# A change to a kernel

A Trainium2 kernel in raw Bass. Each change is traced through the code before it is run; then its result is given, and at the end why.

## The kernel

This version passes the check below. Parts that the changes do not touch are left out, as marked.

~~~python
from contextlib import ExitStack
import numpy as np
import concourse.bass as bass
from concourse import mybir
F32 = mybir.dt.float32
F16 = mybir.dt.float16
U32 = mybir.dt.uint32
I32 = mybir.dt.int32
ALU = mybir.AluOpType
ACT = mybir.ActivationFunctionType
AX = mybir.AxisListType
P = 128
B, D, L = 16, 128, 512
NH, DH = 8, 16
QUADS = NH // 2
LB = L // P
SCALE = DH ** -0.5
EPS = 1e-5
HID = [256, 512, 768, 1024, 256, 512, 768, 1024]
E = len(HID)
LAT = 256
NT = sum(HID) // P
# ... lines 23 to 35 left out
K_ID, K_M1, K_M2, K_ME, K_MO, K_PH, K_IOTA, K_COST, K_E = 0, 128, 256, 384, 385, 386, 388, 396, 428
NCONST = 460
G4 = 4
NG = B // G4
BLK = 256
# ... lines 41 to 49 left out
    def __init__(self, sem, step=1):
        self.sem, self.step, self.value, self.at = sem, step, 0, {}
    def plan(self, *key, n=1):
        self.value += self.step * n
        self.at[key] = self.value
class Clock:
    def __init__(self, eng, period, setup, apart=False):
        self.eng, self.turn, self.period, self.setup = eng, None, period, setup
        self.apart = apart
    def wait(self, tally, *key, apart=False):
        if key not in tally.at:
            assert self.turn is None and key[0] < 0
            return
        v = tally.at[key]
        if self.turn is not None:
            later = (key[0] + self.period,) + key[1:]
            v = v + self.turn * (tally.at[later] - v)
            if apart or self.apart:
                v = self.eng.to_reg(v)
                self.eng.wait_ge(self.setup.sem, self.setup.value)
        self.eng.wait_ge(tally.sem, v)
    def index(self, n):
        return n if self.turn is None else n + self.turn * self.period
# ... lines 73 to 79 left out
    rest = [kt(g(n)).reshape(P, -1) for n in ("down_w", "core_w", "up_w")]
    wall = np.ascontiguousarray(np.concatenate(w1 + w2 + rest, 1))
    col = lambda n: f(g(n)).reshape(-1, P).T
    bcol = np.ascontiguousarray(np.concatenate(
        [col(n + "b1") for n in experts] + [col("down_b")] + half_columns([col(f"e{e}_b1") for e in range(E)]), 1))
    b2 = np.zeros((P, LAT), np.float32)
    for e in range(E):
        b2[e] = f(g(f"e{e}_b2"))
    b2[E] = f(g("shared_b2"))
    rw = np.zeros((P, LB, 32), np.float32)
# ... lines 90 to 101 left out
def constants():
# ... lines 103 to 120 left out
    packed = [e + 8 * (HALVES[e] - 1) + 16 * HBASE[e] + 256 * FIRST[e] for e in range(E)]
# ... lines 122 to 128 stand in the diff
    with ExitStack() as whole:
        ps = lambda n, s, c: c.enter_context(nc.psum_tensor(n, s, F32))
        sb = lambda n, s, d=F32, c=whole: c.enter_context(nc.sbuf_tensor(n, s, d))
        sem = lambda n: whole.enter_context(nc.semaphore(n))
        keep = {
            "cst": sb("cst", [P, NCONST]), "whi": sb("whi", [P, NCOL], F16), "wlo": sb("wlo", [P, NCOL], F16),
            "gate": sb("gate", [P, 6]),
# ... lines 136 to 144 stand in the diff
                    tail, rest = parts_b[name](eng)
                    parts_a[name](eng, tail)
# ... lines 147 to 149 left out
            block.tensor(both("tensor"))
# ... lines 151 to 157 stand in the diff
    X, XA, u = keep["X"], keep["XA"], keep["u"]
    xt = [X[:, i, :] for i in range(2)]
    ct = [X[:, 2 + i, :] for i in range(2)]
    wst = [v[:, :, :].rearrange("p t q -> p (t q)")[:, 0:WCH] for v in (XA, u)]
    stacks = lambda i: [A(f"{n}{i}", [P, 2, QUADS, L], F16) for n in ("QS", "KS")] + [A(f"VT{i}", [P, LB, 2, QUADS, 32])]
# ... lines 163 to 165 left out
    qf, stats = A("qf", [P, L]), A("stats", [P, 6])
    pair.append(stacks(1))
    QS, KS, VT = zip(*pair)
# ... lines 169 to 171 left out
    mv = [A(f"mv{i}", [P, 2]) for i in range(2)]
# ... lines 173 to 175 left out
    cme = A("cme", [P, 2])
# ... lines 177 to 182 stand in the diff
    T = lambda n, step=1: Tally(sem(n), step)
    t_cst, t_gates, t_one, t_vt, t_gate = T("a_cst", 16), T("a_gates", 16), T("a_ones", 16), T("a_vt"), T("a_gate")
    t_set = [T(f"a_set{i}") for i in range(2)]
    t_x, t_c, t_wl = ([T(f"{n}_in{i}", 16) for i in range(2)] for n in ("x", "ctx", "w"))
    t_sq, t_sk = T("q_out", 16), T("k_out", 16)
# ... lines 188 to 194 stand in the diff
    t_max, t_dve, t_pool = T("dve_max"), T("dve_small"), T("pool")
    t_cst.plan("all")
    STEPS, BEHIND = 8, 8
    def pe_jobs(w):
        jobs = []
# ... lines 200 to 229 left out
                t_ring.plan(*k); t_use.plan(*k)
# ... lines 231 to 250 stand in the diff
            t_pool.plan(*k)
# ... lines 252 to 256 left out
        if 0 <= w < B:
            t_wl[w % 2].plan(w)
# ... lines 259 to 269 stand in the diff
            body(ck, w)
        with eng.Fori(0, (B - 6) // 2) as turn:
# ... lines 272 to 274 left out
        ck.turn = None
# ... lines 276 to 281 stand in the diff
            ck.wait(stored, b)
            ck.wait(t_ring, b - 2, "st", 4 * g + 3, 3)
# ... lines 284 to 291 left out
        def load_x(ck, b):
            ck.wait(t_pool, b - 2, "qf")
            sp.dma_start(xt[b % 2], x[ck.index(b)]).then_inc(t_x[b % 2].sem, 16)
        def load_ctx(ck, b):
            ck.wait(t_pool, b - 2, "kl")
            ck.wait(t_ring, b - 2, "vt", 1)
            sp.dma_start(ct[b % 2], ctx_kv[ck.index(b)]).then_inc(t_c[b % 2].sem, 16)
        def load_weights(ck, n):
# ... lines 300 to 306 stand in the diff
                load_ctx(ck, 0)
                for dst, src in ((gate[:, 0:1], gx.partition_broadcast(P)),
                                 (gate[:, 1:2], gf.partition_broadcast(P)), (gate[:, 2:3], gamma.partition_broadcast(P))):
                    sp.dma_start(dst, src).then_inc(t_gates.sem, 16)
# ... lines 311 to 328 left out
            if b < B:
                for side in ((0, 1) if w < 0 else (1, 0)):
                    scr, parts, t_, last = ((sq, qhl, t_sq, "ql"), (sk, khl, t_sk, "kl"))[side]
                    ck.wait(t_pool, b, last)
                    sp.dma_start(scr[ck.index(b)].rearrange("t p q -> p t q"), parts[b % 2][:, :, :]).then_inc(t_.sem, 16)
# ... lines 334 to 353 stand in the diff
        def ring_free(ck, key):
# ... lines 355 to 413 left out
    def scalar(act, tail):
# ... lines 415 to 421 left out
        def body(ck, w):
# ... lines 423 to 425 left out
            for kind, b, *rest in pe_jobs(w):
# ... lines 427 to 448 left out
                if kind == "st":
# ... lines 450 to 453 left out
                    if row:
                        max_row(ck, *row)
                        row = None
                elif kind == "m":
# ... lines 458 to 463 left out
                    row = b, g
# ... lines 465 to 470 left out
            if row:
                max_row(ck, *row)
# ... lines 473 to 478 stand in the diff
                ck.wait(t_x[b % 2], b)
                dve.bn_stats(stats[:, :], xt[i]).then_inc(t_dve.sem, 1)
# ... lines 481 to 486 stand in the diff
                dve.reciprocal(rc[:, :], dc[:, :]).then_inc(t_dve.sem, 1)
        def body(ck, w):
            todo = dve_small(w)
# ... lines 490 to 493 left out
            if 0 <= w < B:
# ... lines 495 to 507 stand in the diff
            pool.memset(VT[i][:, :, :, :, :], 1.0).then_inc(t_vt.sem, 1)
        pool.wait_ge(t_cst.sem, 16)
        def job(ck, b, what):
            i = b % 2
            done = lambda ins: ins.then_inc(t_pool.sem, 1)
# ... lines 513 to 520 left out
            elif what == "num":
                ck.wait(t_pool, b, "nb")
                done(pool.tensor_tensor(tn[:, :], tn[:, :], ao[i][:, :], ALU.add))
            elif what == "att":
# ... lines 525 to 530 stand in the diff
            elif what == "veps":
                done(pool.tensor_scalar(v[:, 1:2], m[:, 1:2], EPS, None, ALU.add))
# ... lines 533 to 559 left out
        def body(ck, w):
# ... lines 561 to 563 left out
            if w < 0:
                pool.wait_ge(t_gate.sem, 1)
                pool.tensor_tensor(gate[:, 5:6], gate[:, 3:4], gate[:, 2:3], ALU.mult).then_inc(t_gate.sem, 1)
# ... lines 567 to 572 stand in the diff
    def free_early(eng):
        eng.wait_ge(t_ring.sem, t_ring.at[B - 2, "st", 7, 3])
        eng.wait_ge(t_pv.sem, t_pv.at[B - 2, 7])
        eng.wait_ge(t_sq.sem, t_sq.value)
        eng.wait_ge(t_sk.sem, t_sk.value)
    def free_products(eng):
        eng.wait_ge(t_pv.sem, t_pv.value)
        eng.wait_ge(t_use.sem, t_use.value)
        eng.wait_ge(t_ev.sem, t_ev.value)
    def free_hosts(eng):
        eng.wait_ge(t_pool.sem, t_pool.at[B - 2, "wlo"])
        eng.wait_ge(t_ring.sem, t_ring.at[B - 1, "vt", 1])
    def free_all(eng):
# ... lines 586 to 597 stand in the diff
    X, XA, u = keep["X"], keep["XA"], keep["u"]
    gsc = nc.dram_tensor("g_rows", [DUMP + BLK, 2 * LAT], F16, kind="Internal").ap()
    ysc = nc.dram_tensor("y_rows", [NJ * BLK, LAT], F32, kind="Internal").ap()
    xbs = nc.dram_tensor("xb_rows", [B, P, L], F32, kind="Internal").ap()
    uh, ul = A("uh", [P, LB, L], F16), A("ul", [P, LB, L], F16)
# ... lines 603 to 609 stand in the diff
    gf_, gh, gl = A("gf", [P, 2, L]), A("gh", [P, 2, L], F16), A("gl", [P, 2, L], F16)
    lg, pe_, pp, t8, t8i = A("lg", [P, G4, E]), A("pexp", [P, G4, E]), A("pp", [P, G4, E]), A("top", [P, G4, 8]), A("topi", [P, G4, 8], U32)
    red = A("red", [P, 8, G4])
# ... lines 613 to 618 left out
    rk, pk, slf = A("rk", [P, G4, E]), A("pk", [P, 2, G4, E]), A("slf", [P, NG, 2, G4])
# ... lines 620 to 628 left out
    ti = tmp[1].bitcast(I32)[:, NJ * E:NJ * (E + 6)].rearrange("p (n j) -> p n j", n=6)
# ... lines 630 to 641 stand in the diff
    ah, al = ([uv[:, (2 * k + i) * 1024:(2 * k + i + 1) * 1024].rearrange("p (n q) -> p n q", n=4) for i in range(2)] for k in range(2))
    af = [flat(X)[:, i * 1024:(i + 1) * 1024].rearrange("p (n q) -> p n q", n=4) for i in range(2)]
# ... lines 644 to 646 left out
    Y = [ps(f"Y{i}", [P, G4, LAT], c) for i in range(2)]
    EH = [ps(f"EH{i}", [P, 2, L], c) for i in range(2)]
    H = [EH[i // 2][:, i % 2, :] for i in range(4)]
# ... lines 650 to 656 stand in the diff
    t_pe, t_act, t_dve, t_pool = T("f_pe"), T("f_act"), T("f_dve"), T("f_pool")
    t_sc = [T(f"scatter_out{i}", 16) for i in range(2)]
# ... lines 659 to 664 left out
    R_ = lambda names: [("r", n) for n in names]
    route_a = ["psum", "prcp", "pp"] + [f"max{t}" for t in range(G4)] + [f"idx{t}" for t in range(G4)] + \
              ["tif", "m1", "m2", "ms", "dz", "cs", "ca"]
    route_b = ["rk", "p1", "p2", "sl", "su"]
    route_c = ["e1", "g1", "g2", "G1", "G2", "G"]
    tables = ["nf", "nz", "ni", "nb", "H", "c1", "c2", "c3", "ex", "dx", "A", "M1", "r1", "M2", "r2", "pki", "D", "valid",
# ... lines 671 to 714 stand in the diff
    bank = lambda *o: H[place[o] % 4]
# ... lines 716 to 733 left out
    for what in PLACES:
# ... lines 735 to 764 left out
    t_z, t_zd, t_zp = T("f_z"), T("f_zd"), T("f_zp")
    def wait(eng, tally, *key):
        if key in tally.at:
# ... lines 768 to 788 stand in the diff
                             (lp[:, :], coreb.partition_broadcast(P)),
                             (rbb[:, :, :], rb.unsqueeze(0).broadcast_to([G4, E]).partition_broadcast(P))):
                sp.dma_start(dst, src).then_inc(t_in.sem, 16)
        def rest():
# ... lines 793 to 807 stand in the diff
            sp.wait_ge(t_zd.sem, 9)
# ... lines 809 to 813 left out
# ... lines 814 to 821 stand in the diff
                    wait(sp, t_pe, "E", j - 4, "h", 1)
                sp.dma_start_transpose(gT[j % 4], gsc[bass.ds(at, BLK), :]).then_inc(t_gt[j % 4].sem, 16)
            for j in range(3):
                load(j)
            sp.wait_ge(t_xs.sem, t_xs.value)
# ... lines 827 to 846 left out
    def tensor(pe):
        def three(dst, wc, mh, ml, first, last, swap=False, skip=False):
# ... lines 849 to 852 left out
        def bias_products(lo, hi):
            for n in range(lo, hi, 4):
                for k, (g_, w_, q) in enumerate((g_, w_, q) for g_, w_ in ((gbh, whi), (gbl, whi), (gbh, wlo)) for q in range(4)):
                    wc = slice(C_W2 + (n + q) * LAT, C_W2 + (n + q + 1) * LAT)
                    m = pe.matmul(Y[0][32 * q:32 * q + 32, 0, :], g_[:, n + q, :], w_[:, wc],
                                  start=(n == 0 and k < 4), stop=(n == NT - 4 and k >= 8))
            return m
        def bank_free(o):
            n = place[o] - 4
            if n >= 0:
# ... lines 863 to 871 left out
                else:
                    wait(pe, t_act, q, name, i)
        def do(r, name, i):
            if (r, name, i) in place:
                bank_free((r, name, i))
# ... lines 877 to 886 stand in the diff
                    m = pe.matmul(dst[32 * k:32 * k + 32, :], rws[:, k, :], uf[:, k, :], start=True, stop=True)
            elif name == "lt":
                wait(pe, t_act, r, "lg", 0)
# ... lines 890 to 898 left out
            elif name == "a":
                if i == 0:
                    for k in range(2):
                        wait(pe, t_pool, r, "gh", k)
                        wait(pe, t_dve, r, "gl", k)
                for k in range(2):
                    c0 = C_W1 + (FIRST[E] + i) * LAT + k * P
                    m = three(dst, slice(c0, c0 + P), gh[:, k, :], gl[:, k, :], k == 0, k == 1)
# ... lines 907 to 914 stand in the diff
# ... lines 915 to 954 left out
        def hidden(j, v):
            wait(pe, t_gt[j % 4], j)
            g = gT[j % 4]
            for n in range(2):
# ... lines 959 to 964 left out
                for s in range(2):
                    tile = 2 * n + s
                    dst = EH[j % 2][:, n, s * BLK:(s + 1) * BLK]
# ... lines 968 to 971 left out
        def output(j, v):
# ... lines 973 to 987 left out
            m.then_inc(t_pe.sem, 1)
# ... lines 989 to 1011 stand in the diff
            at = {}
# ... lines 1013 to 1047 left out
    def scalar(act):
# ... lines 1049 to 1094 left out
        def before_17():
            ends["early"](act)
            act.wait_ge(t_in.sem, t_in.value)
            act.activation(gb[:, :], bc[:, 0:NT], ACT.Gelu).then_inc(t_z.sem, 1)
        def columns(j):
            v = act.value_load(bo[0:1, j:j + 1], min_val=0, max_val=8 * (sum(HALVES) - 1))
            if j >= 2:
# ... lines 1102 to 1123 stand in the diff
            columns(0)
            for j in range(NJ):
                for n in range(2):
                    wait(act, t_pe, "E", j, "h", n)
# ... lines 1128 to 1145 left out
    def vector(dve):
# ... lines 1147 to 1152 left out
        def route(r, what):
# ... lines 1154 to 1164 left out
            if what == "lsub":
# ... lines 1166 to 1172 stand in the diff
                return dve.reciprocal(R(2), R(1))
# ... lines 1174 to 1203 left out
                return dve.tensor_tensor(rk[:, :, :], bank(r, "rk", 0)[:, 0:G4 * E].rearrange("p (t e) -> p t e", e=E),
                                         k2(K2_BASE).unsqueeze(1).broadcast_to([P, G4, E]), ALU.add)
# ... lines 1206 to 1237 left out
                return dve.tensor_copy(nf[:, :], bank(r, "tot", 0)[:, 0:E])
# ... lines 1239 to 1336 left out
        def do(r, name, i):
            if name == "ul":
                wait(dve, t_act, r, "uT", i)
                wait(dve, t_act, r, "uh", i)
                wait(dve, t_pe, r - 1, "h", 1)
                m = dve.tensor_tensor(ul[:, i, :], uf[:, i, :], uh[:, i, :], ALU.subtract)
            elif name == "gl":
                wait(dve, t_act, r, "h", i)
                wait(dve, t_pool, r, "gh", i)
                m = dve.tensor_tensor(gl[:, i, :], gf_[:, i, :], gh[:, i, :], ALU.subtract)
            elif name == "gul":
                wait(dve, t_act, r, "guh", i)
                m = dve.tensor_tensor(gul[:, i, :], uf[:, i, :], guh[:, i, :], ALU.subtract)
            elif name == "sal":
# ... lines 1351 to 1362 stand in the diff
                m = dve.scalar_tensor_tensor(out=xb[r % 2][:, i, :], in0=bank(r, "core", i), scalar=gate[:, 4:5],
                                             in1=xb[r % 2][:, i, :], op0=ALU.mult, op1=ALU.add)
            elif name == "r":
                m = route(r, i)
# ... lines 1367 to 1374 stand in the diff
            dve.tensor_tensor(rbb[:, :, :], rbb[:, :, :], cst[:, K_COST:K_COST + G4 * E].rearrange("p (t e) -> p t e", t=G4),
                              ALU.subtract).then_inc(t_zd.sem, 1)
        def before_17():
            dve.wait_ge(t_zd.sem, 3)
# ... lines 1379 to 1388 left out
        def rest():
            ends["products"](dve)
            dve.memset(Gp[:, :, :], 0.0).then_inc(t_zd.sem, 1)
            dve.wait_ge(t_zd.sem, 4)
            dve.memset(Gp[:, :, E:E + 1], 1.0).then_inc(t_zd.sem, 1)
            dve.tensor_copy(ident16, ident).then_inc(t_zd.sem, 1)
# ... lines 1395 to 1412 stand in the diff
            for j in range(NJ + 1):
# ... lines 1414 to 1504 left out
    def gpsimd(pool):
        cast = lambda dst, src, by=1.0: pool.tensor_scalar(dst, src, by, 1.0, ALU.mult, ALU.mult)
        base = cst[:, K_E:K_E + G4 * E]
        def do(r, name, i):
            if name == "sc":
                wait(pool, t_act, r, "row", i)
                wait(pool, t_dve, r, "r", "su")
                for k in range(2):
                    pool.indirect_dma_start(out=gsc[:, :], out_offset=bass.IndirectOffsetOnAxis(ap=slots[:, r, k, i:i + 1], axis=0),
                                            in_=rows[i % 2][:, :], in_offset=None).then_inc(t_sc[i % 2].sem, 16)
                return
            if name == "gh":
                wait(pool, t_act, r, "h", i)
                wait(pool, t_pe, r - 1, "rt", G4 - 1)
                m = cast(gh[:, i, :], gf_[:, i, :])
            elif name == "sah":
                wait(pool, t_act, r, "a", i)
                wait(pool, t_pe, r - 1, "y", i)
# ... lines 1523 to 1566 stand in the diff
                    wait(pool, t_act, "E", j, n)
                    if j >= 2:
                        wait(pool, t_pe, "E", j - 2, "y")
# ... lines 1570 to 1573 left out
            for g in range(NG):
                for i, t in enumerate(C_GROUPS[g]):
                    if g >= 1:
                        wait(pool, t_dve, "C", g - 1, "y2", i)
                    for k in range(2):
# ... lines 1579 to 1590 stand in the diff
    from concourse.bass_utils import run_bass_kernel_spmd
    nc = bacc.Bacc("TRN2", target_bir_lowering=False, num_devices=1)
    wall, bcol, b2, rw = pack(inputs)
# ... lines 1594 to 1606 left out
~~~

## The check

Each version is built for the chip and then run in the instruction-level simulator with its race detector on. The run must end, and the outputs must be finite and agree with the reference within bounds. A version can fail by a data race, a semaphore race, a deadlock, NaN or inf, wrong values, a read of memory that it has not written, or a refusal by the build. The simulator fills memory that was never written with NaN and refuses most reads of bytes that still belong to an earlier tile.

## Change 1, to the kernel above

~~~diff
--- before.py
+++ after.py
@@ -122,7 +122,8 @@
     d[:, K2_PACK:K2_PACK + E] = np.diff([0] + packed)
     return c
 def program(nc, x, ctx_kv, gx, gf, gamma, wall, bcol, b2, rw, rb, upb, coreb, const, ones, out):
-    att = nc.dram_tensor("att_scratch", [B, P, L], F32, kind="Internal").ap()
+    x1s = nc.dram_tensor("x1_rows", [B, P, L], F32, kind="Internal").ap()
+    us = nc.dram_tensor("u_rows", [B, P, L], F32, kind="Internal").ap()
     sq = nc.dram_tensor("q_scratch", [B, 2, P, L], F16, kind="Internal").ap()
     sk = nc.dram_tensor("k_scratch", [B, 2, P, L], F16, kind="Internal").ap()
     sd = nc.dram_tensor("den_scratch", [B, 2, NH, L], F32, kind="Internal").ap()
@@ -136,9 +137,9 @@
             "X": sb("X", [P, G4, L]), "XA": sb("XA", [P, G4, L]), "u": sb("u", [P, G4, L]),
         }
         with ExitStack() as c:
-            parts_a, ends = attention(nc, c, keep, sb, ps, sem, x, ctx_kv, gx, gf, gamma, wall, const, ones, att, sq, sk, sd)
+            parts_a, ends = attention(nc, c, keep, sb, ps, sem, x, ctx_kv, gx, gf, gamma, wall, const, ones, x1s, us, sq, sk, sd)
         with ExitStack() as c:
-            parts_b = ffn(nc, c, keep, sb, ps, sem, ends, x, att, bcol, b2, rw, rb, upb, coreb, const, out)
+            parts_b = ffn(nc, c, keep, sb, ps, sem, ends, x1s, us, bcol, b2, rw, rb, upb, coreb, const, out)
             block = c.enter_context(nc.Block())
             def both(name):
                 def run(eng):
@@ -151,7 +152,7 @@
             block.scalar(both("scalar"))
             block.vector(both("vector"))
             block.gpsimd(both("gpsimd"))
-def attention(nc, c, keep, sb, ps, sem, x, ctx_kv, gx, gf, gamma, wall, const, ones, att, sq, sk, sd):
+def attention(nc, c, keep, sb, ps, sem, x, ctx_kv, gx, gf, gamma, wall, const, ones, x1s, us, sq, sk, sd):
     cst, whi, wlo, gate = keep["cst"], keep["whi"], keep["wlo"], keep["gate"]
     ident = cst[:, K_ID:K_ID + P]
     A = lambda n, s, d=F32: sb(n, s, d, c)
@@ -177,6 +178,7 @@
     dc, rc = A("dc", [P, NH * L // P]), A("rc", [P, NH * L // P])
     rd = A("rd", [P, L])
     ao = [A(f"ao{i}", [P, L]) for i in range(2)]
+    xr, statx, mvx, lnx = A("xr", [P, L]), A("statx", [P, 6]), A("mvx", [P, 2]), A("lnx", [P, 4])
     nat = [ps(f"nat{i}", [P, 2, L], c) for i in range(2)]
     ring = [ps(f"ring{i}", [P, L], c) for i in range(3)]
     pv = ps("pv", [P, L], c)
@@ -188,7 +190,7 @@
     t_stk = [T(f"stack_in{g}", 16) for g in range(2)]
     t_m = [T(f"max_row_in{g}", 16) for g in range(2)]
     t_ds, t_dc, t_rs, t_rb = T("den_out", 16), T("den_in", 16), T("recip_out", 16), T("recip_in", 16)
-    t_st = T("att_out", 16)
+    t_st, t_xr, t_us = T("x1_out", 16), T("x_again", 16), T("u_out", 16)
     t_nat, t_ring, t_pv = T("pe_nat"), T("pe_ring"), T("pe_pv")
     t_use, t_ev = T("act_ring"), T("act_evac")
     t_wh = T("act_whi")
@@ -231,20 +233,23 @@
     place = {k: n for n, k in enumerate(ring_keys)}
     def dve_small(w):
         return ([(w + 1, "stats"), (w + 1, "aggr")] if w + 1 < B else []) + \
-               ([(w - 2, "recip")] if w >= 2 else [])
+               ([(w - 3, "xstats"), (w - 3, "xaggr")] if w >= 3 else []) + \
+               ([(w - 2, "recip")] if 2 <= w < B + 2 else [])
     def pool_jobs(w):
         jobs = []
         if w + 1 < B:
             keys, queries = ("kh", "kl"), ("negm", "veps", "rstd", "rs", "qf", "qh", "ql")
             jobs += [(w + 1, n) for n in (queries + keys if w < 0 else keys + queries)]
-        if w >= 2:
+        if w >= 3:
+            jobs += [(w - 3, n) for n in ("xnegm", "xveps", "xrstd", "u")]
+        if 2 <= w < B + 2:
             jobs += [(w - 2, n) for n in ("na", "nb", "num")]
         if 0 <= w < B:
             jobs += [(w, "wlo")]
-        if w >= 2:
-            jobs += [(w - 2, "att")]
+        if 2 <= w < B + 2:
+            jobs += [(w - 2, "att"), (w - 2, "x1")]
         return jobs
-    for w in range(-1, B + 2):
+    for w in range(-1, B + 3):
         for k in dve_small(w):
             t_dve.plan(*k)
         for k in pool_jobs(w):
@@ -259,11 +264,13 @@
             t_wh.plan(w)
             for g in range(2):
                 t_m[g].plan(w)
-        if w >= 2:
+        if 2 <= w < B + 2:
             t_ds.plan(w - 2, n=2)
             t_rb.plan(w - 2)
-            for t_ in (t_dc, t_rs, t_st):
+            for t_ in (t_dc, t_rs, t_st, t_xr):
                 t_.plan(w - 2)
+        if w >= 3:
+            t_us.plan(w - 3)
     def over_windows(eng, body, tail, apart=False):
         ck = Clock(eng, 2, t_cst, apart)
         for w in range(-1, 4):
@@ -276,6 +283,7 @@
         for w in range(B - 2, B + 2):
             tail.get(w, lambda: None)()
             body(ck, w)
+    late = {}
     def sync(sp, tail):
         def stack(ck, b, g, side):
             scr, dst, parts, stored = ((sq, QS[b % 2], (0, 1, 0), t_sq), (sk, KS[b % 2], (0, 0, 1), t_sk))[side]
@@ -300,7 +308,7 @@
             ck.wait(t_pool, n - 2, "wlo")
             sp.dma_start(wst[n % 2], wall[:, bass.ds(ck.index(n) * WCH, WCH)]).then_inc(t_wl[n % 2].sem, 16)
         def body(ck, w):
-            b, t = w + 1, w - 2
+            b, t, s = w + 1, w - 2, w - 3
             if w < 0:
                 load_x(ck, 0)
                 sp.dma_start(cst[:, :], const[:, 0:NCONST]).then_inc(t_cst.sem, 16)
@@ -334,20 +342,29 @@
                 stack(ck, b, 0, 0 if w < 0 else 1)
                 stack(ck, b, 0, 1 if w < 0 else 0)
             tail.get((w, "loads"), lambda: None)()
+            if s >= 0:
+                ck.wait(t_pool, s, "u")
+                sp.dma_start(us[ck.index(s)], xr[:, :]).then_inc(t_us.sem, 16)
             if t >= 0:
                 ck.wait(t_dve, t, "recip")
                 sp.dma_start(sd[ck.index(t), 1].rearrange("h (s q) -> (h s) q", s=P // NH), rc[:, :]).then_inc(t_rs.sem, 16)
+                ck.wait(t_us, t - 1)
+                sp.dma_start(xr[:, :], x[ck.index(t)]).then_inc(t_xr.sem, 16)
                 ck.wait(t_rs, t)
                 ck.wait(t_pool, t - 1, "att")
                 sp.dma_start(rd[:, :], sd[ck.index(t), 1].unsqueeze(1).broadcast_to([NH, DH, L])).then_inc(t_rb.sem, 16)
-                ck.wait(t_pool, t, "att")
-                sp.dma_start(att[ck.index(t)], ao[t % 2][:, :]).then_inc(t_st.sem, 16)
+                ck.wait(t_pool, t, "x1")
+                sp.dma_start(x1s[ck.index(t)], ao[t % 2][:, :]).then_inc(t_st.sem, 16)
             if b < B:
                 stack(ck, b, 1, 1)
                 stack(ck, b, 1, 0)
             if w < 0:
                 row_of_ones(0)
                 row_of_ones(1)
+        def last_u():
+            sp.wait_ge(t_pool.sem, t_pool.at[B - 1, "u"])
+            sp.dma_start(us[B - 1], xr[:, :]).then_inc(t_us.sem, 16)
+        late["sync"] = last_u
         over_windows(sp, body, tail, apart=True)
     def tensor(pe, tail):
         pe.wait_ge(t_cst.sem, 16)
@@ -473,6 +490,7 @@
         over_windows(act, body, tail)
     def vector(dve, tail):
         dve.memset(KS[0][:, :, :, :], 0.0).then_inc(t_set[0].sem, 1)
+        PLACED = {1: ("stats",), 2: ("aggr",), 5: ("xstats",), 6: ("xaggr",), 9: ("recip",)}
         def small(ck, b, what):
             i = b % 2
             if what == "stats":
@@ -481,6 +499,13 @@
             elif what == "aggr":
                 ck.wait(t_dve, b, "stats", apart=True)
                 dve.bn_aggr(mv[i][:, :], stats[:, :]).then_inc(t_dve.sem, 1)
+            elif what == "xstats":
+                ck.wait(t_pool, b, "x1")
+                dve.bn_stats(statx[:, :], ao[i][:, :]).then_inc(t_dve.sem, 1)
+            elif what == "xaggr":
+                ck.wait(t_dve, b, "xstats", apart=True)
+                ck.wait(t_pool, b - 1, "xveps", apart=True)
+                dve.bn_aggr(mvx[:, :], statx[:, :]).then_inc(t_dve.sem, 1)
             else:
                 ck.wait(t_dc, b)
                 ck.wait(t_rs, b - 1)
@@ -495,13 +520,17 @@
                 for k in range(16):
                     ck.wait(t_nat, w, k)
                     dve.tensor_reduce(mx[:, 2 * k:2 * k + 2], nat[k % 2][:, :, :], AX.X, ALU.max).then_inc(t_max.sem, 1)
-                    if todo and (k in (1, 2) and todo[0][1] != "recip" or k == 9):
+                    if todo and (todo[0][1] in PLACED.get(k, ())):
                         small(ck, *todo.pop(0))
             for job in todo:
                 small(ck, *job)
             if w < 0:
                 dve.memset(KS[1][:, :, :, :], 0.0).then_inc(t_set[1].sem, 1)
                 dve.memset(QS[1][:, :, :, :], 0.0).then_inc(t_set[1].sem, 1)
+        def last_stats():
+            for what in ("xstats", "xaggr"):
+                small(Clock(dve, 2, t_cst), B - 1, what)
+        late["vector"] = last_stats
         over_windows(dve, body, tail)
     def gpsimd(pool, tail):
         for i in range(2):
@@ -525,6 +554,21 @@
                 ck.wait(t_rb, b)
                 ck.wait(t_pool, b, "num")
                 done(pool.tensor_tensor(ao[i][:, :], tn[:, :], rd[:, :], ALU.mult))
+            elif what == "x1":
+                ck.wait(t_xr, b)
+                ck.wait(t_pool, b, "att")
+                done(pool.tensor_tensor(ao[i][:, :], ao[i][:, :], xr[:, :], ALU.add))
+            elif what == "xnegm":
+                ck.wait(t_dve, b, "xaggr")
+                done(pool.tensor_scalar(lnx[:, 0:1], mvx[:, 0:1], -1.0, None, ALU.mult))
+            elif what == "xveps":
+                done(pool.tensor_scalar(lnx[:, 1:2], mvx[:, 1:2], EPS, None, ALU.add))
+            elif what == "xrstd":
+                ck.wait(t_pool, b, "xveps")
+                done(pool.tensor_tensor(lnx[:, 2:3], lnx[:, 1:2], cst[:, K_PH:K_PH + 1], ALU.pow))
+            elif what == "u":
+                ck.wait(t_pool, b, "xrstd")
+                done(pool.tensor_scalar(xr[:, :], ao[i][:, :], lnx[:, 0:1], lnx[:, 2:3], ALU.add, ALU.mult))
             elif what == "negm":
                 ck.wait(t_dve, b, "aggr")
                 done(pool.tensor_scalar(v[:, 0:1], m[:, 0:1], -1.0, None, ALU.mult))
@@ -567,6 +611,10 @@
                 pool.wait_ge(t_gate.sem, 2)
                 pool.tensor_scalar(cme[:, 0:2], cst[:, K_ME:K_ME + 2], gate[:, 5:6], None, ALU.mult).then_inc(t_gate.sem, 1)
                 pool.wait_ge(t_gate.sem, 3)
+        def last_norm():
+            for what in ("xnegm", "xveps", "xrstd", "u"):
+                job(Clock(pool, 2, t_cst), B - 1, what)
+        late["gpsimd"] = last_norm
         over_windows(pool, body, tail, apart=True)
     def free_stacks(eng):
         eng.wait_ge(t_ring.sem, t_ring.at[B - 2, "st", 7, 3])
@@ -586,12 +634,13 @@
         eng.wait_ge(t_st.sem, t_st.value)
     def stored(eng, b):
         eng.wait_ge(t_st.sem, t_st.at[b,])
+        eng.wait_ge(t_us.sem, t_us.at[b,])
     def scores_read(eng):
         eng.wait_ge(t_max.sem, t_max.value)
     return ({"sync": sync, "tensor": tensor, "scalar": scalar, "vector": vector, "gpsimd": gpsimd},
             {"stacks": free_stacks, "early": free_early, "products": free_products, "hosts": free_hosts, "all": free_all,
-             "stored": stored, "scores": scores_read})
-def ffn(nc, c, keep, sb, ps, sem, ends, x, att, bcol, b2, rw, rb, upb, coreb, const, out):
+             "stored": stored, "scores": scores_read, "late": late})
+def ffn(nc, c, keep, sb, ps, sem, ends, x1s, us, bcol, b2, rw, rb, upb, coreb, const, out):
     cst, whi, wlo, gate = keep["cst"], keep["whi"], keep["wlo"], keep["gate"]
     ident = cst[:, K_ID:K_ID + P]
     A = lambda n, s, d=F32: sb(n, s, d, c)
@@ -603,7 +652,6 @@
     bc, b2s, rws = A("bc", [P, NTS + 2]), A("b2s", [P, LAT]), A("rws", [P, LB, 32])
     rbb, tb, lp = A("rbb", [P, G4, E]), A("tb", [P, L]), A("lp", [P, L])
     gb, zs, Z = A("gb", [P, NT]), A("zs", [P, LAT]), A("Z", [P, LAT])
-    st, mv, lnv = A("st4", [P, G4, 6]), A("mv4", [P, G4, 2]), A("ln4", [P, 2, G4])
     uf = A("uf", [P, LB, L])
     gbs = XA[:, :, :].rearrange("p t q -> p (t q)").bitcast(F16)
     gbh, gbl = (gbs[:, k * NT * 32:(k + 1) * NT * 32].rearrange("p (n c) -> p n c", c=32) for k in range(2))
@@ -630,12 +678,12 @@
     sah = [b2s[:, :].bitcast(F16), A("sah1", [P, L], F16)[:, :]]
     sal = [A(f"sal{i}", [P, L], F16)[:, :] for i in range(2)]
     rows = [A(f"rows{i}", [P, 2 * LAT], F16) for i in range(2)]
-    acc = A("acc", [P, B, LAT])
     guh, gul = A("guh", [P, LB, L], F16), A("gul", [P, LB, L], F16)
     XB = A("XB", [P, G4, L])
     ysb = [A(f"ysb{i}", [P, 2, LAT]) for i in range(2)]
+    acc = A("acc", [P, B, LAT])
     sa = [y[:, :, :].rearrange("p a c -> p (a c)") for y in ysb]
-    xb = [X, XB]
+    xb, ub = [X, XB], [u, XA]
     flat = lambda v: v[:, :, :].rearrange("p a c -> p (a c)")
     gT = [flat(XA).bitcast(F16)[:, i * 1024:(i + 1) * 1024].rearrange("p (k q) -> p k q", k=4) for i in range(4)]
     uv = flat(u).bitcast(F16)
@@ -650,7 +698,7 @@
     RT = [Y[1][:, 2 * i:2 * i + 2, :].rearrange("p t q -> p (t q)").bitcast(F16) for i in range(2)]
     EY = [Y[1][:, 2 * i:2 * i + 2, :] for i in range(2)]
     T = lambda n, step=1: Tally(sem(n), step)
-    t_in, t_xx, t_xs = T("f_in", 16), T("f_x", 16), T("f_xb_out", 16)
+    t_in, t_xx, t_uu, t_xs = T("f_in", 16), T("f_x", 16), T("f_u", 16), T("f_xb_out", 16)
     t_in.plan("all", n=6)
     t_in2 = T("f_in2", 16)
     t_in2.plan("all", n=2)
@@ -671,44 +719,36 @@
               "e", "h", "t", "f", "b", "sub", "ro0", "ro1", "ro2", "ro", "wo0", "wo", "bo0", "bo", "flag"]
     four = lambda name: [(name, k) for k in range(4)]
     def seq(engine, r):
-        cur = lambda ops: [(r, *o) for o in ops if r >= 0]
-        nxt = lambda ops: [(r + 1, *o) for o in ops if r + 1 < NG]
+        cur = lambda ops: [(r, *o) for o in ops if r < NG]
+        old = lambda ops: [(r - 1, *o) for o in ops if r > 0]
         if engine == "pe":
-            return cur([("a", 0), ("a", 1), ("core", 0), ("rt", 0), ("rt", 1), ("rk", 0)]) + \
-                (cur([("tot", 0)]) if r == NG - 1 else []) + \
-                cur([("core", 1)]) + nxt(four("uT")) + cur([("core", 2)]) + nxt([("lg", 0)]) + \
-                cur([("rt", 2), ("rt", 3), ("gt", 0), ("y", 0), ("y", 1)]) + nxt([("lt", 0)]) + cur([("core", 3)]) + nxt([("h", 0), ("h", 1)])
+            return cur(four("uT")) + old([("core", 0), ("core", 1)]) + cur([("lg", 0), ("h", 0), ("lt", 0), ("h", 1)]) + \
+                old([("core", 2), ("core", 3)]) + cur([("a", 0), ("a", 1), ("rk", 0)]) + \
+                (cur([("tot", 0)]) if r == NG - 1 else []) + cur(four("rt")[:2] + [("gt", 0)] + four("rt")[2:] + [("y", 0), ("y", 1)])
         if engine == "act":
-            return cur([("a", 0), ("a", 1), ("row", 0), ("row", 1)]) + nxt([(n, k) for k in range(LB) for n in ("uT", "uh")]) + \
-                nxt([("lg", 0)]) + cur([("row", 2), ("row", 3), ("gt", 0), ("acc", 0), ("acc", 1)]) + \
-                nxt(four("gu") + four("guh")) + nxt([("h", 0), ("h", 1)])
+            return cur([(n, k) for k in range(LB) for n in ("uT", "uh")] + [("lg", 0)] + four("gu") + [("h", 0), ("h", 1)]) + \
+                cur([("a", 0), ("a", 1), ("row", 0), ("row", 1), ("gt", 0)] + four("guh") + [("row", 2), ("row", 3), ("acc", 0), ("acc", 1)])
         if engine == "dve":
-            return cur(R_(route_a)) + cur([("sal", 0), ("sal", 1)]) + cur(R_(route_b)) + \
-                (cur(R_(tables)) if r == NG - 1 else []) + cur([("core", 0)]) + cur(R_(route_c)) + \
-                nxt(four("stats") + four("aggr")) + cur([("core", 1)]) + nxt(four("ul")) + cur([("core", 2)]) + \
-                nxt(R_(["lred", "lb", "lmx", "lsub"])) + cur([("core", 3)]) + nxt(four("gul")) + nxt([("gl", 0), ("gl", 1)])
-        return nxt(four("x1")) + cur([("sah", 0), ("sah", 1), ("e2", 0)]) + \
-            nxt([("negm", 0), ("rstd", 0), ("rstd", 1)] + four("u")) + cur(four("sc")) + nxt(four("xb")) + \
-            nxt(four("pexp")) + nxt([("gh", 0), ("gh", 1)])
+            return cur(four("ul")) + old([("core", 0), ("core", 1)]) + cur(R_(["lred", "lb", "lmx", "lsub"])) + \
+                cur(R_(route_a)) + cur([("gl", 0), ("gl", 1)]) + old([("core", 2), ("core", 3)]) + cur(R_(route_b)) + \
+                (cur(R_(tables[:2])) if r == NG - 1 else []) + cur(R_(route_c)) + cur([("sal", 0), ("sal", 1)]) + cur(four("gul")) + \
+                (cur(R_(tables[2:])) if r == NG - 1 else [])
+        return cur([("pexp", 0), ("gh", 0), ("gh", 1), ("e2", 0)] + four("xb") + [("sah", 0), ("sah", 1)] + four("sc"))
     ENGINES = (("pe", t_pe), ("act", t_act), ("dve", t_dve), ("pool", t_pool))
-    first_part = {"act": (["uT", "uh"], ["lg", "gu", "guh", "h"]), "dve": (["stats", "aggr"], ["ul", "r", "gul", "gl"]),
-                  "pool": (["x1", "negm", "rstd", "u"], ["pexp", "gh", "xb"]), "pe": (["uT"], ["lg", "lt", "h"])}
-    first = {n: [o for names in first_part[n] for o in seq(n, -1) if o[1] in names] for n, _ in ENGINES}
-    first["act"] = [o for o in first["act"] if o[1] not in ("gu", "guh")] + [o for o in first["act"] if o[1] in ("gu", "guh")]
-    first["dve"] = [o for o in first["dve"] if o[1] != "gul"] + [o for o in first["dve"] if o[1] == "gul"]
-    first["pool"] = [o for o in first["pool"] if o[1] != "xb"] + [o for o in first["pool"] if o[1] == "xb"]
+    BODIES = range(NG + 1)
     for name, tally in ENGINES:
-        for o in first[name] + [o for r in range(NG) for o in seq(name, r)]:
+        for o in [o for r in BODIES for o in seq(name, r)]:
             if o[1] != "sc":
                 tally.plan(*o)
     for r in range(NG):
-        t_xx.plan(r, n=2)
+        t_xx.plan(r)
+        t_uu.plan(r)
         for t in range(G4):
             t_sc[t % 2].plan(r, t, n=2)
         if r < NG - 1:
             t_xs.plan(r, n=G4)
     ring = []
-    for o in first["pe"] + [o for r in range(NG) for o in seq("pe", r)]:
+    for o in [o for r in BODIES for o in seq("pe", r)]:
         if o[1] in ("uT", "lg", "lt", "h", "a", "gt", "core", "rk", "tot"):
             ring.append(o)
     place = {o: n for n, o in enumerate(ring)}
@@ -768,21 +808,21 @@
             eng.wait_ge(tally.sem, tally.at[key])
         else:
             assert key[0] in (-1, NG) or key[0] == "C" and key[1] < 0, key
-    def pick(name, *names):
-        return [o for o in first[name] if o[1] in names]
     def sync(sp):
-        def loads(r):
-            for t in range(G4):
-                wait(sp, t_pool, r - 1, "x1", t)
+        def load_u(r):
+            ends["stored"](sp, (r + 1) * G4 - 1)
+            if r >= 2:
+                wait(sp, t_pe, r - 2, "uT", LB - 1)
+            sp.dma_start(ub[r % 2][:, :, :], us[r * G4:(r + 1) * G4].rearrange("t p q -> p t q")).then_inc(t_uu.sem, 16)
+        def load_x(r):
+            ends["stored"](sp, (r + 1) * G4 - 1)
             if r >= 2:
                 wait(sp, t_xs, r - 2)
-            rows_ = slice(r * G4, (r + 1) * G4)
-            sp.dma_start(xb[r % 2][:, :, :], x[rows_].rearrange("t p q -> p t q")).then_inc(t_xx.sem, 16)
-            sp.dma_start(XA[:, :, :], att[rows_].rearrange("t p q -> p t q")).then_inc(t_xx.sem, 16)
+            sp.dma_start(xb[r % 2][:, :, :], x1s[r * G4:(r + 1) * G4].rearrange("t p q -> p t q")).then_inc(t_xx.sem, 16)
         def in_15():
             ends["hosts"](sp)
-            ends["stored"](sp, G4 - 1)
-            loads(0)
+            load_u(0)
+            load_x(0)
         def before_16():
             ends["stacks"](sp)
             for dst, src in ((bc[:, :], bcol[:, 0:NTS + 2]), (b2s[:, :], b2), (rws[:, :, :], rw), (tb[:, :], upb.partition_broadcast(P)),
@@ -793,15 +833,19 @@
             ends["products"](sp)
             sp.dma_start(cs2[:, :], const[:, NCONST:NCONST + NCONST2]).then_inc(t_in2.sem, 16)
             sp.dma_start(tabs[:, :], bcol[:, NTS + 2:NTS + 2 + 8 * sum(HALVES)]).then_inc(t_in2.sem, 16)
+            load_x(1)
             sp.wait_ge(t_z.sem, 4)
-            ends["all"](sp)
-            for r in range(NG):
-                if r + 1 < NG:
-                    loads(r + 1)
-                if r < NG - 1:
-                    for t in range(G4):
-                        wait(sp, t_dve, r, "core", t)
-                        sp.dma_start(xbs[r * G4 + t], xb[r % 2][:, t, :]).then_inc(t_xs.sem, 16)
+            load_u(1)
+            load_u(2)
+            ends["late"]["sync"]()
+            for r in range(NG - 1):
+                if r == 1:
+                    load_u(3)
+                if r >= 1:
+                    load_x(r + 1)
+                for t in range(G4):
+                    wait(sp, t_dve, r, "core", t)
+                    sp.dma_start(xbs[r * G4 + t], xb[r % 2][:, t, :]).then_inc(t_xs.sem, 16)
             zeros = zrow.unsqueeze(1).broadcast_to([P, 2, 2 * LAT])
             blocks = lambda d: d.rearrange("(a p) c -> p a c", p=P)
             wait(sp, t_dve, NG - 1, "r", "nz")
@@ -814,8 +858,7 @@
             for i in range(2):
                 sp.wait_ge(t_sc[i].sem, t_sc[i].value)
             sp.wait_ge(t_zr.sem, 16 * (E + 1))
-            for t in range(G4):
-                wait(sp, t_pool, NG - 1, "x1", t)
+            wait(sp, t_pe, NG - 1, "uT", LB - 1)
             def load(j):
                 at = sp.value_load(ro[0:1, j:j + 1], min_val=0, max_val=DUMP)
                 if j >= 4:
@@ -877,10 +920,9 @@
                 dst = bank(r, name, i)
             if name == "uT":
                 if i == 0:
-                    for t in range(G4):
-                        wait(pe, t_pool, r, "u", t)
+                    wait(pe, t_uu, r)
                 for t in range(G4):
-                    m = pe.transpose(dst[:, t * P:t * P + P], u[:, t, i * P:i * P + P], ident)
+                    m = pe.transpose(dst[:, t * P:t * P + P], ub[r % 2][:, t, i * P:i * P + P], ident)
             elif name == "lg":
                 for k in range(LB):
                     wait(pe, t_act, r, "uT", k)
@@ -907,8 +949,10 @@
             elif name == "rt":
                 if i >= 2:
                     wait(pe, t_act, r, "row", i - 2)
+                elif r >= 1:
+                    wait(pe, t_act, r - 1, "row", i + 2)
                 else:
-                    wait(pe, t_act, r - 1, "row", i + 2)
+                    pe.wait_ge(t_z.sem, 7)
                 for n, g_ in enumerate((gh, gl)):
                     for k in range(2):
                         c0 = (2 * n + k) * P
@@ -989,23 +1033,22 @@
         def rest():
             ends["scores"](pe)
             ends["products"](pe)
-            for o in pick("pe", "uT"):
+            for o in seq("pe", 0):
+                if o[1] == "rk":
+                    pe.wait_ge(t_z.sem, 5)
+                    pe.matmul(Y[1][:, 0, :], cst[:, K_M1:K_M1 + P], zs[:, :], start=True, stop=False)
+                    pe.matmul(Y[1][:, 0, :], cst[:, K_M2:K_M2 + P], b2s[:, :], start=False, stop=True).then_inc(t_z.sem, 1)
+                    pe.wait_ge(t_in2.sem, t_in2.value)
+                    pe.wait_ge(t_zd.sem, 6)
                 do(*o)
-            pe.wait_ge(t_z.sem, 3)
-            bias_products(0, 12)
-            for o in pick("pe", "lg"):
-                do(*o)
-            bias_products(12, 24)
-            for o in pick("pe", "lt", "h"):
-                do(*o)
-            bias_products(24, NT).then_inc(t_z.sem, 1)
-            pe.wait_ge(t_z.sem, 5)
-            pe.matmul(Y[1][:, 0, :], cst[:, K_M1:K_M1 + P], zs[:, :], start=True, stop=False)
-            pe.matmul(Y[1][:, 0, :], cst[:, K_M2:K_M2 + P], b2s[:, :], start=False, stop=True).then_inc(t_z.sem, 1)
-            pe.wait_ge(t_z.sem, 7)
-            pe.wait_ge(t_zd.sem, 6)
-            pe.wait_ge(t_in2.sem, t_in2.value)
-            for r in range(NG):
+                if o[1:] == ("uT", LB - 1):
+                    pe.wait_ge(t_z.sem, 3)
+                    bias_products(0, 12)
+                elif o[1:] == ("h", 0):
+                    bias_products(12, 24)
+                elif o[1:] == ("h", 1):
+                    bias_products(24, NT).then_inc(t_z.sem, 1)
+            for r in BODIES[1:]:
                 for o in seq("pe", r):
                     do(*o)
             wait(pe, t_dve, NG - 1, "r", "wo")
@@ -1102,22 +1145,20 @@
                 wait(act, t_act, "E", j - 2, 1)
             act.copy(bcur[:, j % 2, :], tabs[:, bass.ds(v, 8)]).then_inc(t_bc.sem, 1)
         def rest():
-            for o in pick("act", "uT", "uh"):
-                do(*o)
-            act.wait_ge(t_zp.sem, 1)
-            ends["products"](act)
-            for o in pick("act", "lg", "h"):
-                do(*o)
-            act.wait_ge(t_z.sem, 4)
-            act.copy(zs[:, :], Y[0][:, 0, :]).then_inc(t_z.sem, 1)
-            act.wait_ge(t_z.sem, 6)
-            act.copy(Z[:, :], Y[1][:, 0, :]).then_inc(t_z.sem, 1)
-            ends["all"](act)
-            for o in pick("act", "gu", "guh"):
-                do(*o)
-            for r in range(NG):
+            for r in BODIES:
                 for o in seq("act", r):
+                    if o == (0, "lg", 0):
+                        act.wait_ge(t_zp.sem, 1)
+                        ends["products"](act)
+                    elif o == (0, "acc", 0):
+                        ends["all"](act)
                     do(*o)
+                    if o == (0, "h", 1):
+                        act.wait_ge(t_z.sem, 4)
+                        act.copy(zs[:, :], Y[0][:, 0, :]).then_inc(t_z.sem, 1)
+                    elif o == (0, "a", 1):
+                        act.wait_ge(t_z.sem, 6)
+                        act.copy(Z[:, :], Y[1][:, 0, :]).then_inc(t_z.sem, 1)
             wait(act, t_dve, NG - 1, "r", "bo")
             act.wait_ge(t_in2.sem, t_in2.value)
             act.wait_ge(t_xs.sem, t_xs.value)
@@ -1166,7 +1207,7 @@
                 own("lmx")
                 return dve.tensor_tensor(lg[:, :, :], lg[:, :, :], wide(R(0)), ALU.subtract)
             if what == "psum":
-                wait(dve, t_pool, r, "pexp", G4 - 1)
+                wait(dve, t_pool, r, "pexp", 0)
                 return dve.tensor_reduce(R(1), pe_[:, :, :], AX.X, ALU.add)
             if what == "prcp":
                 own("psum")
@@ -1351,12 +1392,6 @@
                 wait(dve, t_pool, r, "sah", i)
                 m = dve.scalar_tensor_tensor(out=sal[i], in0=sa[i], scalar=0.1, in1=sah[i],
                                              op0=ALU.mult, op1=ALU.subtract)
-            elif name == "stats":
-                wait(dve, t_pool, r, "x1", i)
-                m = dve.bn_stats(st[:, i, :], xb[r % 2][:, i, :])
-            elif name == "aggr":
-                wait(dve, t_dve, r, "stats", i)
-                m = dve.bn_aggr(mv[:, i, :], st[:, i, :])
             elif name == "core":
                 wait(dve, t_pe, r, "core", i)
                 wait(dve, t_pool, r, "xb", i)
@@ -1367,8 +1402,6 @@
             m.then_inc(t_dve.sem, 1)
         def before_16():
             ends["stacks"](dve)
-            for o in pick("dve", "stats", "aggr"):
-                do(*o)
             dve.memset(gbh[:, :, :], 0.0).then_inc(t_zd.sem, 1)
             dve.memset(gbl[:, :, :], 0.0).then_inc(t_zd.sem, 1)
             dve.wait_ge(t_in.sem, t_in.value)
@@ -1395,18 +1428,16 @@
             dve.memset(carry[:, 0, :], 0.0).then_inc(t_zd.sem, 1)
             dve.memset(hc[:, :, :], 0.0).then_inc(t_zd.sem, 1)
             dve.wait_ge(t_zd.sem, 8)
-            for o in pick("dve", "ul", "r", "gl"):
-                do(*o)
-            ends["all"](dve)
-            for o in pick("dve", "gul"):
-                do(*o)
             dve.wait_ge(t_in2.sem, t_in2.value)
-            for r in range(NG):
+            for r in BODIES:
                 if r == 1:
-                    dve.wait_ge(t_z.sem, 7)
                     dve.memset(zrow, 0.0).then_inc(t_zd.sem, 1)
                 for o in seq("dve", r):
+                    if o == (0, "gl", 0):
+                        ends["late"]["vector"]()
                     do(*o)
+                if r == 0:
+                    dve.wait_ge(t_z.sem, 7)
             wait(dve, t_dve, NG - 1, "r", "flag")
             dve.memset(ysb[1][:, :, :], 0.0).then_inc(t_zd.sem, 1)
             dve.wait_ge(t_zd.sem, 10)
@@ -1523,44 +1554,29 @@
                 m = cast(sah[i], sa[i], 0.1)
             elif name == "pexp":
                 wait(pool, t_dve, r, "r", "lsub")
-                m = pool.tensor_tensor(pe_[:, i, :], base[:, 0:E], lg[:, i, :], ALU.pow)
+                m = pool.tensor_tensor(pe_[:, :, :], base.rearrange("p (t e) -> p t e", t=G4), lg[:, :, :], ALU.pow)
             elif name == "e2":
                 wait(pool, t_dve, r, "r", "dz")
                 m = pool.tensor_tensor(red[:, 4, :], base[:, 0:G4], red[:, 3, :], ALU.pow)
             elif name == "xb":
-                wait(pool, t_pool, r, "u", i)
+                wait(pool, t_xx, r)
                 if r == 0 and i == 0:
                     pool.wait_ge(t_zp.sem, 2)
                 m = pool.tensor_tensor(xb[r % 2][:, i, :], xb[r % 2][:, i, :], tb[:, :], ALU.add)
-            elif name == "x1":
-                wait(pool, t_xx, r)
-                m = pool.tensor_tensor(xb[r % 2][:, i, :], xb[r % 2][:, i, :], XA[:, i, :], ALU.add)
-            elif name == "negm":
-                wait(pool, t_dve, r, "aggr", G4 - 1)
-                m = pool.tensor_scalar(lnv[:, 0, :], mv[:, :, 0], -1.0, 1.0, ALU.mult, ALU.mult)
-            elif name == "rstd" and i == 0:
-                m = pool.tensor_scalar(lnv[:, 1, :], mv[:, :, 1], EPS, None, ALU.add)
-            elif name == "rstd":
-                wait(pool, t_pool, r, "rstd", 0)
-                m = pool.tensor_tensor(lnv[:, 1, :], lnv[:, 1, :], cst[:, K_PH:K_PH + 1].broadcast_to([P, G4]), ALU.pow)
-            elif name == "u":
-                wait(pool, t_pool, r, "rstd", 1)
-                wait(pool, t_pe, r - 1, "uT", LB - 1)
-                m = pool.tensor_scalar(u[:, i, :], xb[r % 2][:, i, :], lnv[:, 0, i:i + 1], lnv[:, 1, i:i + 1], ALU.add, ALU.mult)
             m.then_inc(t_pool.sem, 1)
         def before_att_14():
-            for o in pick("pool", "x1", "negm", "rstd", "u"):
-                do(*o)
             pool.wait_ge(t_in.sem, t_in.value)
             pool.tensor_tensor(tb[:, :], tb[:, :], lp[:, :], ALU.add).then_inc(t_zp.sem, 1)
             pool.wait_ge(t_zp.sem, 1)
             pool.tensor_scalar(tb[:, :], tb[:, :], gate[:, 4:5], 1.0, ALU.mult, ALU.mult).then_inc(t_zp.sem, 1)
         def rest():
-            for o in pick("pool", "xb"):
-                do(*o)
-            ends["all"](pool)
-            for r in range(NG):
+            ends["products"](pool)
+            for r in BODIES:
                 for o in seq("pool", r):
+                    if o == (0, "e2", 0):
+                        ends["late"]["gpsimd"]()
+                    elif o == (0, "sah", 0):
+                        pool.wait_ge(t_z.sem, 6)
                     do(*o)
             for j in range(NJ):
                 for n in range(2):
@@ -1579,12 +1595,7 @@
                         pool.indirect_dma_start(out=yg[i][:, k * LAT:(k + 1) * LAT], out_offset=None, in_=ysc[:, :],
                                                 in_offset=bass.IndirectOffsetOnAxis(ap=places[:, t // G4, k, t % G4:t % G4 + 1], axis=0)
                                                 ).then_inc(t_yg[i].sem, 16)
-        def before_att_15():
-            pool.wait_ge(t_zp.sem, 2)
-            ends["products"](pool)
-            for o in pick("pool", "pexp", "gh"):
-                do(*o)
-        return {(B - 2, "att"): before_att_14, (B - 1, "att"): before_att_15}, rest
+        return {(B - 2, "att"): before_att_14}, rest
     return {"sync": sync, "tensor": tensor, "scalar": scalar, "vector": vector, "gpsimd": gpsimd}
 def kernel(**inputs):
     import concourse.bacc as bacc
~~~

### Trace

1. Hunks in order.
 - `program`: DRAM `att` is replaced by `x1s` and `us`, and the signatures follow.
 - `attention`: new SBUF `xr` [128,512] F32, `statx`, `mvx`, `lnx`; new tallies `t_xr`, `t_us`.
 - `dve_small`/`pool_jobs`: jobs for w-3, guards `w < B + 2`, and planning to window B+2.
 - `sync`: stores u, loads x again, stores x1, and adds `last_u`.
 - `vector`/`gpsimd`: `xstats`, `xaggr`, `x1`, `xnegm`, `xveps`, `xrstd`, `u`, then `last_stats` and `last_norm`.
 - `stored` gains a `t_us` wait.
 - `ffn`: `st4`, `mv4`, `ln4` go; `acc` moves after `ysb`; `ub = [u, XA]`; new sequences; new first-body schedule; `ends["all"]` is removed on sync, dve and pool.

2. Tally period. The unrolled windows are -1..3, the loop runs (16-6)//2 = 5 trips of two windows (4..13), then B-2..B+1 = 14..17. Jobs at w-3 reach b = 14 in window 17, and b = 15 is planned at w = 18, outside the body. The three `late` functions issue it: `xstats`, `xaggr`; four pool jobs; the last u store. `Clock(dve, 2, t_cst)` has turn None, so absolute values serve. In window 18 `pool_jobs` gives only the four w-3 jobs and `dve_small` the two, so planned order equals issued order.

3. Steady loop, even window 4: t = 2, s = 1. Do the keys used with `turn` have successors? `(b-1,"xveps")` for b = 1 is key (0,"xveps"), and +2 exists. For b = 0 the key is absent, turn None, key[0] = -1, so the assertion passes. `t_us` at (t-1): t = 0 gives -1, legal.

4. Does `xr` stay ordered? Window w on sync: wait u(s), store xr, wait `t_us`(t-1) = s, load x(t), then `x1`(t) waits `t_xr`. Pool `x1`(t) reads xr, and `u`(t) in the next window writes xr after `xaggr`(t), which needs `x1`(t). Store s = t-1 completes before the load. Closed.

5. Does `ao[t%2]` survive? `x1` writes it in place; DMA `x1s` reads it. `u`(t) in window t+3 reads it while the DMA only reads. The next write of that slot is `na`/`nb` or ACT evacuation for t+2, at window t+4. The `t_st` waits are on left-out lines. `u`(t) precedes `att`(t+2) in pool order. The only printed writer of `ao` is `att` and x1, with `num` reading ao as an input, so another writer exists for `nb`/evac. In window t+4, pool's `na`/`nb` for t+2 come after window t+3's `u`(t), and before them pool's `num`(t+1) has waited for `nb`(t+1), whose count also covers `u`(t). The `xstats`(t) reader on DVE finished before `u`(t) through `xaggr`→`xnegm`. Closed as far as the printed lines go.

6. `lnx`, `mvx`. `xnegm` writes lnx col 0 while `u`(b-1) may be unfinished? `xnegm`(b) waits only `xaggr`(b), which waits `x1`(b), issued after `u`(b-1) on pool. Pool count reaching `x1`(b) implies the u increment too. `xaggr`(b) overwrites mvx after waiting `xveps`(b-1). `u` waits `xrstd`, whose count includes `xnegm`. `statx`: `xstats`(b) after `x1`(b), after `u`(b-1), after `xaggr`(b-1). Closed.

7. Deadlock inside a window. Pool in window w: queries/keys, u(s), na, nb, num, wlo, att(t), x1(t). DVE at k = 5, 6 runs `xstats`(s), needing `x1`(s) from window w-1. Sync issues the s store before recip's wait, placed at k = 9. Pool u(s) waits for `xaggr` at k = 6, not behind anything of t. DVE todo order is stats, aggr, xstats, xaggr, recip, all ascending in k; in window 15 (no stats) xstats pops at k = 5. In windows 16, 17 the leftovers run. Sync waits u(s) after "loads"; pool's qf and ql for b come before u(s), while sync's stack-1 copies follow. PE's natural scores of w depend on stacks of w, loaded in w-1. No cycle is visible.

8. `late` order. Pool `last_norm` is issued at (0,"e2",0), DVE `last_stats` before (0,"gl",0), sync `last_u` after `load_u(2)`. For body 0 pool runs pexp, gh 0, gh 1, then late, then e2. DVE: route_a runs, including "dz", before late stats, then `gl`. Pool's gh needs ACT h, not gl. Late pool waits `xaggr`(15), issued by DVE after route_a, which needs pexp, already issued. Fine. Sync: `load_x(1)` waits `stored`(7), `load_u(2)` waits stored(11), both t_us values from the windows. `load_u(2)` also waits PE uT(0,3). `load_u(3)` at r = 1 needs stored(15) after `last_u`. Closed.

9. Sync's wait `t_z >= 4` before `load_u(1)` into XA. XA holds gbh/gbl used by `bias_products`. PE issues the last group after h 1, incrementing t_z to 4. PE h 1 stands behind PE lt, which needs ACT lg: "h" in PE needs uh and ul; does it need sync? t_in2 is loaded before; `load_x(1)` writes XB with stored(7). No dependency on load_u(1). XB is a ffn tensor; which attention bytes lie under it is settled by `products` or by a left-out placement. The old code waited `ends["all"]` on sync before `loads(1)`, which wrote XB and XA. Now `load_x(1)` follows stacks, products, hosts and stored(7), without `ends["all"]`.

10. Space under XB: attention must keep live during late work `xr`, `statx`, `mvx`, `lnx`, `ao`, `tn`, `rd`, `dc`, `rc`. These are allocated in attention's context after QS/KS/VT etc., with ao and xr near its end. The ffn list moved `acc` after `ysb`, so `acc` (16*256*4 = 16 KiB) falls at the list's end, over these late buffers. ACT waits `ends["all"]` before (0,"acc",0), which matches that intent. XB, ysb and rows then slide 16 KiB lower; removing st4/mv4/ln4 slides them 160 bytes more. Does `ends["all"]` itself cover u(15)? Its printed tail is `t_st` value; the other lines are left out. If it includes `t_pool.value`, it covers u(15), but not the final t_us store that reads `xr`.

11. Does the final `us[15]` DMA out of `xr` race with `acc`? ACT's acc(0) waits `ends["all"]`; the printed `free_all` is unchanged and has `t_st` but its middle lines are not shown and cannot mention the new `t_us`. Does xr lie under acc? Attention after xr allocates only `statx`, `mvx`, `lnx`: 24+8+16 bytes, padded little. So xr is near the attention top; ffn's `acc` is last in the shown order, followed by whatever else. Whether acc body 0 (t 0..1 or group 0, first 4 KiB) covers xr depends on totals not formable here. The acc body of r = 3 needs uT(3), hence load_u(3), which waits stored(15) with t_us, and that of r = 2 needs load_x(2), which SP issues after it; acc of r = 0, 1 do not. Yet acc(0) waits PE y(0), which follows a and rt, which need gl, which DVE issues after late stats; the u store then takes some 2 µs after pool's u. Nothing in the printed code orders the store's read with acc(0) and acc(1), but overlap is unproved.

12. Other removed waits. zs/Z order: ACT lg waits `t_zp >= 1` and products; pool in `rest` waits products. Z: PE `t_z >= 5`, ACT copy Z after `a 1` waits 6, increments to 7. PE issues the M1/M2 matmuls into Y[1] bank before rk; ring order places them after a 0, a 1. ACT's a 1 needs PE a 1, done. PE's first `rt` waits t_z 7 as RT aliases Y[1]. Pool waits t_z 6 before sah, since `sah[0]` aliases b2s, read by the M2 matmul. DVE's `sal` waits sah; gul aliases nothing shown. Closed.

13. zrow: DVE formerly waited t_z 7 first; now it waits at the end of body 0. Counts on t_zd, 8 then 9, unchanged. `ub[0]` = u: PE uT(r) two bodies on waits uT(r-2) at load. In the final phase gT over XA waits uT(NG-1); ah/al over u follow later. PE's uT(3) reads XA, uT(2) reads u. Closed.

14. xb race: `xb` writes X after `t_xx`, core adds later; load_x(2) waits t_xs(0). Planned n is now 1. `t_uu` may have two loads in flight: load_u(1) and load_u(2) share `t_uu`. PE waits `t_uu` 32 for r = 1; load_u(2) could supply increments towards 32. Is load 1 complete? Between them only PE's uT(0,3), already past because t_z 4 was. So loads 1 and 2 fly together on one semaphore, and a wait at 32 can be met by the second load's increments: the Trainium skill's DMA page says this can pass before the earlier DMA has landed. load_u(1) waits t_z 4 and stored(7), load_u(2) stored(11) and uT(0,3): neither load waits for t_uu 32.

15. Does the same hit `t_xx`? load_x(0) and load_x(1): between them `before_16` and `rest` have no t_xx wait, and pool's xb(0) waits 16 of 32. The first is issued in window 15's tail, the second after products and others; no printed line orders them through t_xx either. But after load_x(0) SP stores us[12] on the same queue and engines and waits for that store's full count (`ck.wait(t_us, t - 1)` in window 15), so only the `t_uu` pair has unordered increments against a wait on an intermediate value.

16. Weighing. The attention additions close. The possible `xr`/`acc` overlap rests on unseen placement. The t_uu pair rests on printed lines: two DMA increments of 16 on one semaphore with a wait for the first one's value. Forecast: a semaphore race reported by the detector.

Verdict before the run: it fails with a semaphore race (chance of passing: 35 in 100).

### Result

The version failed with a data race.

~~~text
RaceCondition: Single-core race (core 0)
READ(u) without proper synchronization with prior op WRITE(u) that updates f_u to 16, but this READ only waited on f_u >= 0. The prior op is SDMA packets on HWDGE queue of SP (qSPDynamicHW) engines 0,1,2,3,4,5,6,7,8,9,10,11,12,13,14,15 (#384 on engine 0).
Prior Instruction I-619 :  SP DMACopy wait:S[u_out]>=64 out=[dt.float32@u_set:[[2048, 128], [512, 4], [1, 512]]] in=[dt.float32@u_rows_set:[[512, 128], [65536, 4], [1, 512]]] queue=qSPDynamicHW mode=Copy oob_is_err=True cce_op=AluOpType.bypass single_packet=False ant_dge_precooked=True  update:S[f_u]+=16
Current Instruction I-12006 : ACT TensorCopy wait:S[w_in1]>=128 out=[dt.float16@whi_set+24000:[[25600, 128], [1, 400]]] in=[dt.float32@u_set:[[2048, 128], [1, 400]]] 
~~~

## Trying a fix

SP's I-619 is `load_u(0)`: it waits `u_out` >= 64, fills `u` and raises `f_u` to 16. ACT's I-12006 reads `u` after `w_in1` >= 128: eight odd loads, so weight chunk 15 in `wst[1]`, cast to `whi` column 24000 = 15 * 1600. `in_15` waits `hosts`, which counts only `wlo` of chunk 14, held in `XA`. The change set this off with `ub = [u, XA]` and `load_u(0)` there. The load must follow `wlo` 15. `before_16` can wait for it; `in_15` likely runs before the work that frees it. Swapping `ub` would collide with `gbh` in `XA`. Step 14 holds: load_u(2) needs its predecessor's completion on `f_u`; the loads on `f_x` get the same wait. `free_all` also lacks the last store from `xr`.

~~~diff
--- before.py
+++ after.py
@@ -633,4 +633,7 @@
     def free_all(eng):
         eng.wait_ge(t_st.sem, t_st.value)
+        eng.wait_ge(t_us.sem, t_us.value)
+    def free_staged(eng):
+        eng.wait_ge(t_pool.sem, t_pool.at[B - 1, "wlo"])
     def stored(eng, b):
         eng.wait_ge(t_st.sem, t_st.at[b,])
@@ -640,5 +643,5 @@
     return ({"sync": sync, "tensor": tensor, "scalar": scalar, "vector": vector, "gpsimd": gpsimd},
             {"stacks": free_stacks, "early": free_early, "products": free_products, "hosts": free_hosts, "all": free_all,
-             "stored": stored, "scores": scores_read, "late": late})
+             "stored": stored, "scores": scores_read, "staged": free_staged, "late": late})
 def ffn(nc, c, keep, sb, ps, sem, ends, x1s, us, bcol, b2, rw, rb, upb, coreb, const, out):
     cst, whi, wlo, gate = keep["cst"], keep["whi"], keep["wlo"], keep["gate"]
@@ -811,4 +814,5 @@
     def sync(sp):
         def load_u(r):
+            wait(sp, t_uu, r - 1)
             ends["stored"](sp, (r + 1) * G4 - 1)
             if r >= 2:
@@ -816,4 +820,5 @@
             sp.dma_start(ub[r % 2][:, :, :], us[r * G4:(r + 1) * G4].rearrange("t p q -> p t q")).then_inc(t_uu.sem, 16)
         def load_x(r):
+            wait(sp, t_xx, r - 1)
             ends["stored"](sp, (r + 1) * G4 - 1)
             if r >= 2:
@@ -822,8 +827,9 @@
         def in_15():
             ends["hosts"](sp)
-            load_u(0)
             load_x(0)
         def before_16():
             ends["stacks"](sp)
+            ends["staged"](sp)
+            load_u(0)
             for dst, src in ((bc[:, :], bcol[:, 0:NTS + 2]), (b2s[:, :], b2), (rws[:, :, :], rw), (tb[:, :], upb.partition_broadcast(P)),
                              (lp[:, :], coreb.partition_broadcast(P)),
~~~

The load of `u` now follows `wlo` 15. Pool issues that before `x1` 13, which SP awaits in window 15, so no deadlock is expected. Loads on `f_u` and `f_x` become chained, and `acc` waits for the last store from `xr`; that store depends on nothing after `acc`. No semaphore or space is added. The main risk is a second fault under `XB`, `rows` or `ysb`, whose overlap with late attention buffers rests on left-out allocations. The outcome is close to even. Chance of passing: 54 in 100.

The patched version passed the check.

The run confirms the repair of the reported pair; the patched version was not run on a chip. The chained loads and the last-store wait came along untested alone. The patch cures the fault and gives up overlap between load_u(1) and load_u(2). One correction: `free_hosts` does not count only `wlo` 14; it also waits for `t_ring.at[B - 1, "vt", 1]`, which frees no weights. The placing of `in_15` was a guess at left-out lines.

## Why change 1 failed

The message names a write and a read of `u` that nothing orders. A load that refills a buffer must be ordered after the last engine instruction that reads the old contents. The Trainium skill's DMA page says that DMA engines do not wait on semaphores: any wait happens on the issuing sequencer before dispatch. So SP has to make the wait, directly or through a later event that implies it, before it issues the load. Before the change, the early loads went to `X` and to `XA`, and `hosts` covered `XA`'s last weights. On a chip the load could overwrite weights before they are cast.

The trace in hindsight. Step 13 treated `ub[0] = u` only through the PE's later `uT` waits. No step asked what `u` holds when `in_15` issues the first load. The printed lines `for v in (XA, u)`, `wst[n % 2]` and `t_pool.at[B - 2, "wlo"]` answer it.

Step 16 ranked wrongly: the race on `u` comes before the wait that the `t_uu` pair would meet. Step 14 did find a second hazard: the later load's increments are ordered neither after the wait for the earlier load nor after the increments that this wait counts. The run stopped before showing it, and the patched version does not have it.

The suspicion about `xr` and `acc` in step 11 remains unproved; no run shows it as a fault. Two details on that path were wrong. Steps 10 and 11 speak of lines of `free_all` that are not shown, but its whole body before the fix is printed: the single wait for `t_st.value`, so it covers neither the last u job nor its store. Step 10 also lets `rows` slide by 16 KiB, but `rows` is allocated before `acc` in both versions; moving `acc` shifts `guh`, `gul`, `XB` and `ysb`.

To carry over. When a change moves an early load into another reused buffer, work out which last tenant holds that buffer (here by chunk parity) and check that the old guard waits for that tenant, not for the old buffer's.
